# A change to a kernel

A Trainium2 kernel in Tile for eight cores. Each change is traced through the code before it is run; then its result is given, and at the end why.

## The inputs

From the reference program:

~~~python
kernel_name = 'mk_flamingo_gated_d1_seqx_r8_e7659c'
~~~

The reference program's inputs, by name, type and shape, before any split over the cores:

~~~text
x: bfloat16 [8, 256, 128]
ctx_1024: bfloat16 [8, 1601, 128]
mask_SxS2_fk0: bfloat16 [256, 1601]
g_xattn: bfloat16 [1]
g_ffn: bfloat16 [1]
L0_xattn_Wq: bfloat16 [128, 128]
L0_xattn_bq: bfloat16 [128]
L0_xattn_Wk: bfloat16 [128, 128]
L0_xattn_bk: bfloat16 [128]
L0_xattn_Wv: bfloat16 [128, 128]
L0_xattn_bv: bfloat16 [128]
L0_xattn_Wo: bfloat16 [128, 128]
L0_xattn_bo: bfloat16 [128]
L0_ffn_W_fc: bfloat16 [512, 128]
L0_ffn_b_fc: bfloat16 [512]
L0_ffn_A_fc: bfloat16 [16, 128]
L0_ffn_B_fc: bfloat16 [512, 16]
L0_ffn_W_proj: bfloat16 [128, 512]
L0_ffn_b_proj: bfloat16 [128]
L0_ffn_A_proj: bfloat16 [16, 512]
L0_ffn_B_proj: bfloat16 [128, 16]
~~~

## The kernel

This version passes the check below.

~~~python
import ml_dtypes
import numpy as np
import concourse.bass as bass
import concourse.tile as tile
from concourse import mybir
from concourse.libnrt import ArmIdentity, fabric_of
F32 = mybir.dt.float32
BF16 = mybir.dt.bfloat16
ALU = mybir.AluOpType
ACTF = mybir.ActivationFunctionType
AX = mybir.AxisListType
ET = mybir.EngineType
PSUM = bass.MemoryType.PSUM
CORES = ("core_a", "core_b", "hbm")
P = 128
S = 256
D = 128
H = 16
HD = 8
S2 = 1601
W = 400
K0 = S2 - W
NT = 3
LEFT = W - NT * P
EARLY = 1280
KT = (S2 + P - 1) // P
FF = 512
R = 16
MAGIC = 12582912.0
EPS = 1e-5
ARMS = 512
NODE = 128
SCALE = HD ** -0.5
def input_shard_spec():
    return {"x": (CORES, None, None), "ctx_1024": (CORES, None, None)}
def to_rank_zero(arm):
    rank = arm.logical % 8
    node = int(arm) // NODE
    zero = next(a.pa for a in (ArmIdentity(k, n=ARMS) for k in range(node * NODE, (node + 1) * NODE))
                if a.logical == arm.logical - rank)
    me = arm.pa
    mask = fabric_of("TRN2").get_dma_mask(me.rid, int(me.se_id), zero.rid, int(zero.se_id))
    return rank, zero, mask
def kernel(tc, ins, outs):
    nc = tc.nc
    x = ins["x"]
    ctx = ins["ctx_1024"]
    mask = ins["mask_SxS2_fk0"]
    out = outs[0]
    pp = np.arange(P)
    tab = np.zeros((P, H * LEFT + 64), np.float32)
    tab[:, 0:H * LEFT] = np.repeat(pp[:, None] // HD == np.arange(H)[None, :], LEFT, axis=1)
    tab[:, H * LEFT:] = np.repeat(pp[:, None] // LEFT == np.arange(8)[None, :], HD, axis=1)
    table = nc.inline_tensor(tab.astype(ml_dtypes.bfloat16))
    indt = nc.inline_tensor(((pp[:, None] // HD) % 4 == np.arange(4)[None, :]).astype(np.float32))
    with (
        tc.sbuf_pool(name="const", bufs=1) as cp,
        tc.sbuf_pool(name="work", bufs=1) as wp,
        tc.sbuf_pool(name="attn", bufs=6) as ap_,
        tc.tile_pool(name="ps", bufs=2, space=PSUM) as ps,
        tc.tile_pool(name="pm", bufs=2, space=PSUM) as pm,
        tc.tile_pool(name="acc", bufs=1, space=PSUM) as accp,
        tc.manual_schedule(engines={ET.PE, ET.Activation, ET.DVE, ET.Pool, ET.SP}),
    ):
        def big(dtype=F32):
            n = 1024 if dtype == F32 else 2048
            return ps.tile([P, n], dtype, tag="S", name="S")
        def small(dtype=F32):
            n = 512 if dtype == F32 else 1024
            return pm.tile([P, n], dtype, tag="m", name="m")
        def mat(name, src, eng, shape=(P, D)):
            t = wp.tile(list(shape), BF16, name=name)
            eng.dma_start(out=t[:], in_=src)
            return t
        x_sb = mat("x_sb", x[0, :, :].rearrange("(p t) d -> p t d", t=2), nc.sync, (P, 2, D))
        cw = mat("cw", ctx[0, K0:S2, :].rearrange("(p t) d -> p t d", t=5), nc.scalar, (80, 5, D))
        Wk = mat("Wk", ins["L0_xattn_Wk"][:, :], nc.scalar)
        nc.scalar.preload_act_table_set("natural_log_exp_and_others")
        Wq = mat("Wq", ins["L0_xattn_Wq"][:, :], nc.sync)
        bk = mat("bk", ins["L0_xattn_bk"][:].unsqueeze(1), nc.sync, (D, 1))
        bq = mat("bq", ins["L0_xattn_bq"][:].unsqueeze(1), nc.sync, (D, 1))
        wrow = mat("wrow", mask[0:1, K0:S2], nc.sync, (1, W))
        gates = wp.tile([1, 2], BF16, name="gates")
        nc.sync.dma_start(out=gates[:, 0:1], in_=ins["g_xattn"][:].unsqueeze(0))
        nc.sync.dma_start(out=gates[:, 1:2], in_=ins["g_ffn"][:].unsqueeze(0))
        WW = wp.tile([P, 2, FF], BF16, name="WW")
        nc.sync.dma_start(out=WW[:, 0, :].rearrange("p (c d) -> p c d", c=4),
                          in_=ins["L0_ffn_W_fc"][:, :].rearrange("(c p) d -> p c d", p=P))
        nc.sync.dma_start(out=WW[:, 1, :], in_=ins["L0_ffn_W_proj"][:, :])
        Bf = mat("Bf", ins["L0_ffn_B_fc"][:, :].rearrange("(c p) r -> p c r", p=P), nc.sync, (P, 4, R))
        Bp = mat("Bp", ins["L0_ffn_B_proj"][:, :], nc.sync, (P, R))
        bv = mat("bv", ins["L0_xattn_bv"][:].unsqueeze(1), nc.sync, (D, 1))
        Wo = mat("Wo", ins["L0_xattn_Wo"][:, :], nc.sync)
        Af = mat("Af", ins["L0_ffn_A_fc"][:, :], nc.sync, (R, D))
        Ap = mat("Ap", ins["L0_ffn_A_proj"][:, :], nc.sync, (R, FF))
        bo = mat("bo", ins["L0_xattn_bo"][:].unsqueeze(1), nc.sync, (D, 1))
        bp = mat("bp", ins["L0_ffn_b_proj"][:].unsqueeze(0), nc.sync, (1, D))
        bf = mat("bf", ins["L0_ffn_b_fc"][:].unsqueeze(0), nc.sync, (1, FF))
        M3 = wp.tile([P, 3, S2], BF16, name="M3")
        nc.sync.dma_start(out=M3[:, 0:2, :], in_=mask[:, :].rearrange("(p t) k -> p t k", t=2))
        nc.sync.dma_start(out=M3[0:P - 1, 2, :], in_=mask[:, :].rearrange("(p t) k -> p t k", t=2)[1:P, 0, :])
        nc.sync.dma_start(out=M3[P - 1:P, 2, :], in_=mask[S - 1:S, :])
        cd = mat("cd", ctx[0, 0:EARLY, :].rearrange("(p t) d -> p t d", p=P), nc.sync, (P, EARLY // P, D))
        dead = wp.tile([120, 11], BF16, name="dead")
        nc.sync.dma_start(out=dead[:], in_=bass.AP(mask.tensor if hasattr(mask, "tensor") else mask, 0, [[10, 120], [1, 11]]))
        ident = cp.tile([P, P], BF16, name="ident")
        nc.gpsimd.memset(ident[:], 0.0)
        nc.gpsimd.affine_select(out=ident[:], in_=ident[:], compare_op=ALU.not_equal, fill=1.0, base=0,
                                pattern=[[-1, P]], channel_multiplier=1)
        ind = cp.tile([P, 4], F32, name="ind")
        nc.gpsimd.dma_start(out=ind[:], in_=indt[:, :])
        Wv = mat("Wv", ins["L0_xattn_Wv"][:, :], nc.gpsimd)
        ct = cp.tile([P, tab.shape[1]], BF16, name="ct")
        nc.gpsimd.dma_start(out=ct[:], in_=table[:, :])
        bm1 = ct[:, 0:H * LEFT].rearrange("p (h k) -> p h k", h=H)
        bm2f = ct[:, H * LEFT:]
        zz = cp.tile([P, S], BF16, name="zz")
        nc.vector.memset(zz[:].bitcast(F32), 0.0)
        ones = cp.tile([1, W], BF16, name="ones")
        nc.vector.memset(ones[:], 1.0)
        epst = cp.tile([P, 1], F32, name="epst")
        nc.vector.memset(epst[:], EPS)
        onef = cp.tile([P, 1], F32, name="onef")
        nc.vector.memset(onef[:], 1.0)
        onesf = cp.tile([2, P], F32, name="onesf")
        nc.vector.memset(onesf[:], 1.0)
        onesv = cp.tile([P, 4, HD], BF16, name="onesv")
        nc.vector.memset(onesv[:], 1.0)
        Vb, Ob = [], []
        for t in range(NT):
            v = cp.tile([P, 4, 160], BF16, name=f"Vb{t}")
            nc.gpsimd.memset(v[:].rearrange("p g c -> p (g c)").bitcast(F32), 0.0)
            Vb.append(v)
            o = cp.tile([P, 160], BF16, name=f"Ob{t}")
            nc.gpsimd.memset(o[:].bitcast(F32), 0.0)
            Ob.append(o)
        identf = cp.tile([P, P], F32, name="identf")
        nc.vector.tensor_copy(identf[:], ident[:])
        CI = cp.tile([P, 2, D], BF16, name="CI")
        nc.vector.tensor_scalar(CI[:, 0, :], ident[:], -1.0 / D, None, op0=ALU.add)
        nc.vector.tensor_copy(CI[:, 1, :], ident[:])
        dscale = cp.tile([P, 3, P], F32, name="dscale")
        for i, v in enumerate((1e30, 1e-5, 0.04)):
            nc.gpsimd.tensor_scalar(dscale[:, i, :], ident[:], v, None, op0=ALU.mult)
        onec = cp.tile([P, 1], BF16, name="onec")
        nc.gpsimd.memset(onec[:], 1.0)
        good = wp.tile([P, 20], BF16, name="good")
        nc.gpsimd.memset(good[:], 1.0)
        every = wp.tile([P, 7, 2, D], BF16, name="every")
        nc.gpsimd.memset(every[:].rearrange("p r t d -> p (r t d)").bitcast(F32), 0.0)
        accV = accp.tile([P, 512], F32, name="accV")
        accS = accp.tile([P, 512], F32, name="accS")
        def warm(n, o, acc=False, cols=S):
            for i in range(n):
                nc.tensor.matmul(o[:, 0:cols], zz[:, 0:P], zz[:, 0:cols], start=not acc, stop=not acc)
        warm(8, accS)
        warm(4, accS, cols=P)
        def ln_stats(src, tag, bias=None):
            st = wp.tile([P, 2, 6], F32, name="st" + tag)
            mvv = wp.tile([P, 2, 2], F32, name="mvv" + tag)
            rs = wp.tile([P, 2, 1], F32, name="rs" + tag)
            for t in range(2):
                nc.vector.bn_stats(st[:, t, :], src[:, t, :])
            for t in range(2):
                nc.vector.bn_aggr(mvv[:, t, :], st[:, t, :])
            nc.scalar.activation(rs[:], mvv[:, :, 1:2], ACTF.Ln, bias=epst[:])
            if bias is None:
                nc.scalar.activation(rs[:], rs[:], ACTF.Exp, scale=-0.5)
            else:
                nc.scalar.activation(rs[:], rs[:], ACTF.Exp, scale=-0.5, bias=bias)
            return mvv, rs
        def ln_apply(dst, src, mvv, rs):
            for t in range(2):
                nc.vector.tensor_scalar(dst[:, t, :], src[:, t, :], mvv[:, t, 0:1], rs[:, t, :],
                                        op0=ALU.subtract, op1=ALU.mult)
        xps = small(BF16)
        for t in range(2):
            nc.tensor.transpose(xps[:, S + t * P:S + (t + 1) * P], x_sb[:, t, :], ident[:])
        cps = small(BF16)
        for t in range(5):
            nc.tensor.transpose(cps[:, t * 80:(t + 1) * 80], cw[:, t, :], ident[0:80, 0:80])
        warm(5, accS, cols=P)
        mvv1, rs1 = ln_stats(x_sb, "1")
        bqk = wp.tile([P, 2], F32, name="bqk")
        nc.gpsimd.tensor_copy(bqk[:, 0:1], bq[:])
        nc.gpsimd.tensor_copy(bqk[:, 1:2], bk[:])
        cT = wp.tile([P, W], BF16, name="cT")
        nc.scalar.copy(cT[:], cps[:, 0:W])
        xn = wp.tile([P, 2, D], BF16, name="xn")
        ln_apply(xn, x_sb, mvv1, rs1)
        for t in range(2):
            nc.tensor.transpose(xps[:, t * P:(t + 1) * P], xn[:, t, :], ident[:])
            warm(1, accS, cols=P)
        nc.tensor.matmul(accV[:, 0:W], Wk[:], cT[:], start=True, stop=True)
        xT = wp.tile([P, S], BF16, name="xT")
        nc.vector.tensor_copy(xT[:], xps[:, 0:S])
        kT = wp.tile([P, W], BF16, name="kT")
        nc.scalar.activation(kT[:, 0:P], accV[:, 0:P], ACTF.Identity, bias=bqk[:, 1:2])
        nc.tensor.matmul(accS[:, 0:S], Wq[:], xT[:], start=True, stop=True)
        kpad = wp.tile([P, 4, W], BF16, name="kpad")
        def keypad(j, lo, hi):
            nc.vector.tensor_scalar(kpad[:, j, lo:hi], kT[:, lo:hi], ind[:, j:j + 1], None, op0=ALU.mult)
        keypad(0, 0, P)
        keypad(1, 0, P)
        qs = wp.tile([P, S], BF16, name="qs")
        nc.scalar.activation(qs[:], accS[:, 0:S], ACTF.Identity, bias=bqk[:, 0:1])
        nc.scalar.activation(kT[:, P:W], accV[:, P:W], ACTF.Identity, bias=bqk[:, 1:2])
        keypad(2, 0, P)
        keypad(3, 0, P)
        wT = wp.tile([1, W], BF16, name="wT")
        nc.gpsimd.tensor_copy(wT[:].rearrange("o (t p) -> o t p", t=5), wrow[:].rearrange("o (p t) -> o t p", t=5))
        wl = wp.tile([1, 8, LEFT], BF16, name="wl")
        nc.gpsimd.tensor_copy(wl[:], wT[:, NT * P:W].unsqueeze(1).to_broadcast([1, 8, LEFT]))
        cTl = wp.tile([P, 8, LEFT], BF16, name="cTl")
        nc.gpsimd.tensor_copy(cTl[:], cT[:, NT * P:W].unsqueeze(1).to_broadcast([P, 8, LEFT]))
        def scores(t, jp, hf):
            s = big()
            for jj in range(2):
                for gi in range(2):
                    r0 = 32 * (2 * hf + gi)
                    nc.tensor.matmul(s[:, gi * 512 + jj * S:gi * 512 + (jj + 1) * S],
                                     kpad[r0:r0 + 32, 2 * jp + jj, t * P:(t + 1) * P], qs[r0:r0 + 32, :],
                                     start=True, stop=True)
            a = ap_.tile([P, 4, S], BF16, name="a")
            nc.scalar.activation(a[:].rearrange("p j q -> p (j q)"), s[:], ACTF.Exp, scale=SCALE)
            return a
        def values(t, jp, aa):
            for jj in range(2):
                j = 2 * jp + jj
                first = t == 0 and j == 0
                for g in range(4):
                    nc.tensor.matmul(accS[32 * g:32 * g + 32, 0:S], Ob[t][:, j * 32:j * 32 + 32],
                                     aa[g // 2][:, (g % 2) * 2 + jj, :], start=first, stop=False,
                                     tile_position=(0, 32 * g))
                for g in range(4):
                    nc.tensor.matmul(accV[32 * g:32 * g + 32, 0:S], Vb[t][:, g, j * 32:j * 32 + 32],
                                     aa[g // 2][:, (g % 2) * 2 + jj, :], start=first, stop=False,
                                     tile_position=(0, 32 * g))
        def scores_left():
            s = big()
            for hf in range(2):
                r0 = 64 * hf
                nc.tensor.matmul(s[:, hf * 512:hf * 512 + S], kblk[r0:r0 + 64, :, :].rearrange("p h k -> p (h k)"),
                                 qs[r0:r0 + 64, :], start=True, stop=True)
            a = ap_.tile([P, 4, S], BF16, name="a")
            nc.scalar.activation(a[:, 0:2, :], s[:].rearrange("p (a q) -> p a q", a=2)[:, :, 0:S], ACTF.Exp,
                                 scale=SCALE)
            return a
        def values_left(a):
            for hf in range(2):
                nc.tensor.matmul(accS[64 * hf:64 * hf + 64, 0:S], OL[:], a[:, hf, :], start=False, stop=True,
                                 tile_position=(0, 64 * hf))
            for hf in range(2):
                nc.tensor.matmul(accV[64 * hf:64 * hf + 64, 0:S], VL[:, hf, :], a[:, hf, :], start=False, stop=True,
                                 tile_position=(0, 64 * hf))
        pairs = [(t, jp) for t in range(NT) for jp in range(2)]
        A = {}
        def sc_(i):
            t, jp = pairs[i // 2]
            A[i] = scores(t, jp, i % 2)
        def va_(p):
            values(*pairs[p], (A[2 * p], A[2 * p + 1]))
        sc_(0)
        for t in range(NT + 1):
            l = wT[:, t * P:(t + 1) * P] if t < NT else wl[:].rearrange("p a b -> p (a b)")
            nc.tensor.matmul(accS[:, 504 + t:505 + t], l, ones[:, 0:1], start=True, stop=True)
        wk = wp.tile([P, NT + 1], F32, name="wk")
        nc.scalar.activation(wk[:], accS[:, 504:504 + NT + 1], ACTF.Exp)
        tg1 = wp.tile([1, 2], F32, name="tg1")
        nc.scalar.activation(tg1[:], gates[:], ACTF.Exp, scale=-2.0)
        vps = small()
        for t in range(NT):
            nc.tensor.matmul(vps[:, t * P:(t + 1) * P], cT[:, t * P:(t + 1) * P], Wv[:], start=True, stop=True)
        nc.tensor.matmul(vps[:, NT * P:(NT + 1) * P], cTl[:].rearrange("p a b -> p (a b)"), Wv[:],
                         start=True, stop=True)
        sc_(1)
        warm(7, accV)
        def buildv(t):
            nc.vector.tensor_scalar(Ob[t][:].rearrange("p (j c) -> p j c", c=40)[:, :, 0:HD], onesv[:],
                                    wk[:, t:t + 1], None, op0=ALU.mult)
            nc.vector.tensor_scalar(Vb[t][:].rearrange("p g (j c) -> p g j c", c=40)[:, :, :, 0:HD],
                                    vps[:, t * P:(t + 1) * P].rearrange("p (g j d) -> p g j d", g=4, j=4),
                                    wk[:, t:t + 1], None, op0=ALU.mult)
        keypad(0, P, W)
        keypad(1, P, W)
        xraw = wp.tile([P, S], BF16, name="xraw")
        nc.vector.tensor_copy(xraw[:], xps[:, S:2 * S])
        buildv(0)
        for j in range(2, 4):
            nc.gpsimd.tensor_scalar(kpad[:, j, P:W], kT[:, P:W], ind[:, j:j + 1], None, op0=ALU.mult)
        mx = wp.tile([P, 2], F32, name="mx")
        for i in range(2):
            nc.vector.tensor_reduce(mx[:, i:i + 1], WW[:, i, :], axis=AX.X, op=ALU.max, apply_absolute_value=True)
        buildv(1)
        buildv(2)
        VL = wp.tile([P, 2, 64], BF16, name="VL")
        OL = wp.tile([P, 64], BF16, name="OL")
        for hf in range(2):
            nc.vector.scalar_tensor_tensor(VL[:, hf, :], vps[:, NT * P + hf * 64:NT * P + hf * 64 + 64],
                                           wk[:, NT:NT + 1], bm2f, op0=ALU.mult, op1=ALU.mult)
        nc.vector.tensor_scalar(OL[:], bm2f, wk[:, NT:NT + 1], None, op0=ALU.mult)
        nc.vector.tensor_scalar(tg1[:], tg1[:], 1.0, None, op0=ALU.add)
        nc.vector.reciprocal(tg1[:], tg1[:])
        nc.vector.tensor_scalar(tg1[:], tg1[:], 2.0, -1.0, op0=ALU.mult, op1=ALU.add)
        kblk = wp.tile([P, 8, LEFT], BF16, name="kblk")
        kl = kT[:, NT * P:W]
        for hf in range(2):
            r0 = hf * 64
            nc.gpsimd.tensor_tensor(kblk[r0:r0 + 64, :, :],
                                    kl[r0:r0 + 64, :].unsqueeze(1).to_broadcast([64, 8, LEFT]),
                                    bm1[r0:r0 + 64, hf * 8:hf * 8 + 8, :], op=ALU.mult)
        dm = wp.tile([P, 2 * S2], BF16, name="dm")
        nc.gpsimd.tensor_tensor(dm[:], M3[:, 0:2, :].rearrange("p t k -> p (t k)"),
                                M3[:, 1:3, :].rearrange("p t k -> p (t k)"), op=ALU.subtract)
        nc.gpsimd.tensor_scalar(good[:, 1:5], wk[:], 7.0, None, op0=ALU.is_le)
        nc.gpsimd.tensor_scalar(good[0:120, 5:16], dead[:], -1e8, None, op0=ALU.is_le)
        nc.gpsimd.tensor_scalar(good[:, 18:19], bqk[:, 0:1], 100.0, None, op0=ALU.is_le)
        nc.gpsimd.tensor_scalar(good[:, 19:20], bqk[:, 0:1], -100.0, None, op0=ALU.is_ge)
        sc_(2)
        warm(3, accV)
        sc_(3)
        va_(0)
        sc_(4)
        ms = small()
        nc.tensor.transpose(ms[0:2, 320:448], mx[:], identf[:])
        mr = wp.tile([2, 1], F32, name="mr")
        nc.vector.tensor_reduce(mr[:], ms[0:2, 320:448], axis=AX.X, op=ALU.max)
        dg = wp.tile([2, 2], F32, name="dg")
        nc.vector.tensor_scalar(dg[:], identf[0:2, 0:2], mr[:], None, op0=ALU.mult)
        TW = small(BF16)
        for i in range(2):
            for c in range(4):
                nc.tensor.transpose(TW[:, i * FF + c * P:i * FF + (c + 1) * P], WW[:, i, c * P:(c + 1) * P], ident[:])
        sc_(5)
        nc.tensor.matmul(ms[:, 448:450], onesf[:], dg[:], start=True, stop=True)
        nc.tensor.matmul(ms[:, 450:452], onesf[0:1, :], tg1[:], start=True, stop=True)
        va_(1)
        sc = wp.tile([P, 4], F32, name="sc")
        nc.vector.tensor_scalar(sc[:, 0:2], ms[:, 448:450], 1.0 / 127.0, None, op0=ALU.mult)
        nc.vector.tensor_copy(sc[:, 2:4], ms[:, 450:452])
        isc = wp.tile([P, 2], F32, name="isc")
        nc.vector.reciprocal(isc[:], sc[:, 0:2])
        tmp = wp.tile([P, 2, FF], F32, name="tmp")
        for i in range(2):
            nc.vector.tensor_scalar(tmp[:, i, :], TW[:, i * FF:(i + 1) * FF], isc[:, i:i + 1], MAGIC,
                                    op0=ALU.mult, op1=ALU.add)
        sc_(6)
        bps = ms[:, 0:320].bitcast(BF16)
        for c in range(4):
            nc.tensor.transpose(bps[0:R, c * P:(c + 1) * P], Bf[:, c, :], ident[:])
        nc.tensor.transpose(bps[0:R, 512:512 + P], Bp[:], ident[:])
        nc.tensor.matmul(ms[:, 456:457], Wo[:], bv[:], start=True, stop=True)
        BT = wp.tile([R, FF + P], BF16, name="BT")
        nc.vector.tensor_scalar(BT[:, 0:FF], bps[0:R, 0:FF], isc[0:R, 0:1], 2.0, op0=ALU.mult, op1=ALU.mult)
        nc.vector.tensor_scalar(BT[:, FF:], bps[0:R, FF:FF + P], isc[0:R, 1:2], 2.0, op0=ALU.mult, op1=ALU.mult)
        bof = wp.tile([P, 1], F32, name="bof")
        nc.vector.tensor_tensor(bof[:], ms[:, 456:457], bo[:], op=ALU.add)
        bo2 = wp.tile([P, 1], BF16, name="bo2")
        nc.vector.tensor_tensor(bo2[:], bof[:], sc[:, 2:3], op=ALU.mult)
        sc_(7)
        va_(2)
        warm(1, accV, acc=True)
        WoX = wp.tile([P, 2, D], BF16, name="WoX")
        wmean = wp.tile([P, 1], F32, name="wmean")
        nc.vector.tensor_reduce(wmean[:], Wo[:], axis=AX.X, op=ALU.add)
        nc.vector.tensor_scalar(wmean[:], wmean[:], 1.0 / D, None, op0=ALU.mult)
        nc.vector.tensor_scalar(WoX[:, 0, :], Wo[:], wmean[:], sc[:, 2:3], op0=ALU.subtract, op1=ALU.mult)
        nc.vector.tensor_scalar(WoX[:, 1, :], Wo[:], sc[:, 2:3], None, op0=ALU.mult)
        bp2 = wp.tile([1, D], BF16, name="bp2")
        nc.gpsimd.tensor_scalar(bp2[:], bp[:], isc[0:1, 1:2], None, op0=ALU.mult)
        sg = wp.tile([P, 1], F32, name="sg")
        nc.gpsimd.tensor_tensor(sg[:], sc[:, 1:2], sc[:, 3:4], op=ALU.mult)
        lnsc = wp.tile([P, 1], F32, name="lnsc")
        nc.vector.tensor_scalar(tmp[:, 0, :], tmp[:, 0, :], MAGIC + 127.0, MAGIC - 128.0, op0=ALU.min, op1=ALU.max)
        sc_(8)
        WT = []
        for i in range(2):
            f = small()
            for c in range(4):
                if i == 0:
                    nc.tensor.matmul(f[:, c * P:(c + 1) * P], Af[:], BT[:, c * P:(c + 1) * P], start=True, stop=True)
                else:
                    nc.tensor.matmul(f[:, c * P:(c + 1) * P], Ap[:, c * P:(c + 1) * P], BT[:, FF:FF + P],
                                     start=True, stop=True)
            w = wp.tile([P, FF], BF16, name=f"WT{i}")
            if i == 1:
                nc.vector.tensor_scalar(tmp[:, 1, :], tmp[:, 1, :], MAGIC + 127.0, MAGIC - 128.0, op0=ALU.min,
                                        op1=ALU.max)
            nc.vector.scalar_tensor_tensor(w[:], tmp[:, i, :], -MAGIC, f[:], op0=ALU.add, op1=ALU.add)
            WT.append(w)
            if i == 0:
                sc_(9)
                nc.scalar.activation(lnsc[:], sc[:, 0:1], ACTF.Ln)
                va_(3)
                warm(1, accV, acc=True)
                sc_(10)
        WfT, WpT = WT
        sc_(11)
        va_(4)
        warm(1, accV, acc=True)
        aL = scores_left()
        va_(5)
        values_left(aL)
        halves = [slice(t * P, (t + 1) * P) for t in range(2)]
        def normalise(cT2):
            rec = wp.tile([P, S], F32, name="rec")
            for h in halves:
                nc.scalar.activation(rec[:, h], accS[:, h], ACTF.Ln)
            for h in halves:
                nc.scalar.activation(rec[:, h], rec[:, h], ACTF.Exp, scale=-1.0)
            for h in halves:
                nc.vector.tensor_tensor(cT2[:, h], accV[:, h], rec[:, h], op=ALU.mult)
        def finish(cT2, y, sfx, fill):
            x1p = big()
            for t in range(2):
                o = x1p[:, t * 512:t * 512 + S]
                nc.tensor.matmul(o, xraw[:, halves[t]], CI[:].rearrange("p a d -> p (a d)"), start=True, stop=False)
                nc.tensor.matmul(o, bo2[:].to_broadcast([P, P]), CI[:].rearrange("p a d -> p (a d)"), start=False,
                                 stop=False)
            for t in range(2):
                nc.tensor.matmul(x1p[:, t * 512:t * 512 + S], cT2[:, halves[t]], WoX[:].rearrange("p a d -> p (a d)"),
                                 start=False, stop=True)
            fill(0)
            hps = big()
            for c in range(4):
                nc.tensor.matmul(hps[:, c * S:(c + 1) * S], bf[:, c * P:(c + 1) * P], ones[:, 0:S],
                                 start=(c % 2 == 0), stop=False)
            yps = small()
            for t in range(2):
                nc.tensor.matmul(yps[:, t * S:t * S + D], ones[:, 0:P], bp2[:], start=(t == 0), stop=False)
            sq = wp.tile([P, 2, D], F32, name="sq" + sfx)
            ssq = wp.tile([P, 2], F32, name="ssq" + sfx)
            rs2 = wp.tile([P, 2], F32, name="rs2" + sfx)
            nc.scalar.activation(sq[:, 0, :], x1p[:, 0:D], ACTF.Square, accum_out=ssq[:, 0:1])
            nc.scalar.activation(sq[:, 1, :], x1p[:, 512:512 + D], ACTF.Square, accum_out=ssq[:, 1:2])
            nc.scalar.activation(rs2[:], ssq[:], ACTF.Ln, scale=1.0 / D, bias=epst[:])
            nc.scalar.activation(rs2[:], rs2[:], ACTF.Exp, scale=-0.5, bias=lnsc[:])
            nc.scalar.preload_act_table_set("gelu_and_others")
            xn2 = wp.tile([P, 2, D], BF16, name="xn2" + sfx)
            fill(1)
            xps2 = small(BF16)
            for t in range(2):
                nc.vector.tensor_scalar(xn2[:, t, :], x1p[:, t * 512:t * 512 + D], rs2[:, t:t + 1], None, op0=ALU.mult)
            for t in range(2):
                nc.tensor.transpose(xps2[:, t * P:(t + 1) * P], xn2[:, t, :], ident[:])
            xT2 = wp.tile([P, S], BF16, name="xT2" + sfx)
            nc.vector.tensor_copy(xT2[:], xps2[:, 0:S])
            x1 = wp.tile([P, 2, D], F32, name="x1" + sfx)
            nc.vector.tensor_copy(x1[:], x1p[:].rearrange("p (t a d) -> p t a d", t=2, a=4)[:, :, 1, :])
            hT = wp.tile([P, 4, S], BF16, name="hT" + sfx)
            for c in range(4):
                nc.tensor.matmul(hps[:, c * S:(c + 1) * S], WfT[:, c * P:(c + 1) * P], xT2[:], start=False,
                                 stop=(c % 2 == 1))
            for c in range(2):
                nc.scalar.activation(hT[:, 2 * c:2 * c + 2, :].rearrange("p c q -> p (c q)"),
                                     hps[:, c * 512:(c + 1) * 512], ACTF.Gelu)
            fill(2)
            for c2 in range(2):
                for t in range(2):
                    o = yps[:, t * S:t * S + D]
                    for c in (2 * c2, 2 * c2 + 1):
                        nc.tensor.matmul(o, hT[:, c, t * P:(t + 1) * P], WpT[:, c * P:(c + 1) * P], start=False,
                                         stop=(c == 3 and t == 1))
            for t in range(2):
                nc.vector.scalar_tensor_tensor(y[:, t, :], yps[:, t * S:t * S + D], sg[:], x1[:, t, :], op0=ALU.mult,
                                               op1=ALU.add)
        res = wp.tile([P, 4], F32, name="res")
        tot = wp.tile([1, 2], F32, name="tot")
        flagt = wp.tile([1, 1], mybir.dt.int32, name="flagt")
        flag = []
        def checks(stage):
            if stage == 0:
                gram = small()
                n = EARLY // P
                for i in range(n):
                    nc.tensor.matmul(gram[:, P:2 * P], cd[:, i, :], cd[:, i, :], start=(i == 0), stop=False)
                for w in (Wq, Wk):
                    nc.tensor.matmul(gram[:, 2 * P:3 * P], w[:], w[:], start=False, stop=False)
                cols = list(range(0, 2 * S2 - P, P)) + [2 * S2 - P]
                for c in cols:
                    nc.tensor.matmul(gram[:, 0:P], dm[:, c:c + P], dm[:, c:c + P], start=False, stop=(c == cols[-1]))
                junk = wp.tile([P, 3 * P], F32, name="junk")
                nc.vector.tensor_reduce(res[:, 1:2], accS[:, 0:S], axis=AX.X, op=ALU.max)
                nc.vector.tensor_reduce(res[:, 2:3], accS[:, 0:S], axis=AX.X, op=ALU.min)
                nc.vector.scalar_tensor_tensor(junk[:], gram[:, 0:3 * P], 1.0, dscale[:].rearrange("p a d -> p (a d)"),
                                               op0=ALU.mult, op1=ALU.mult, accum_out=res[:, 0:1])
                nc.gpsimd.tensor_scalar(good[:, 0:1], res[:, 0:1], 1.0, None, op0=ALU.is_le)
                nc.gpsimd.tensor_scalar(good[:, 16:17], res[:, 1:2], 2.0 ** 60, None, op0=ALU.is_le)
                nc.gpsimd.tensor_scalar(good[:, 17:18], res[:, 2:3], 2.0 ** -60, None, op0=ALU.is_ge)
            elif stage == 1:
                cnt = small()
                nc.tensor.matmul(cnt[0:1, 0:20], onec[:], good[:], start=True, stop=False)
                nc.tensor.matmul(cnt[0:1, 32:36], onef[:], wk[:], start=False, stop=True)
                nc.vector.tensor_reduce(tot[:, 0:1], cnt[0:1, 0:20], axis=AX.X, op=ALU.add)
                nc.vector.tensor_reduce(tot[:, 1:2], cnt[0:1, 32:36], axis=AX.X, op=ALU.add)
                nc.vector.tensor_scalar(tot[:, 1:2], tot[:, 1:2], 0.9, None, op0=ALU.is_ge)
                nc.vector.scalar_tensor_tensor(tot[:, 0:1], tot[:, 0:1], 20 * P - 0.5, tot[:, 1:2], op0=ALU.is_ge,
                                               op1=ALU.mult)
                nc.vector.tensor_scalar(flagt[:], tot[:, 0:1], 0.5, None, op0=ALU.is_lt)
            else:
                flag.append(nc.values_load(flagt[:], min_val=0, max_val=1,
                                           skip_runtime_bounds_check_because="a comparison gives 0 or 1"))
        def whole_attention(cT3):
            nc.scalar.preload_act_table_set("natural_log_exp_and_others")
            ca = wp.tile([P, KT, D], BF16, name="ca")
            nc.sync.dma_start(out=ca[:, 0:KT - 1, :], in_=ctx[0, 0:(KT - 1) * P, :].rearrange("(c p) d -> p c d", p=P))
            nc.sync.dma_start(out=ca[0:S2 - (KT - 1) * P, KT - 1, :], in_=ctx[0, (KT - 1) * P:, :])
            n = [min(P, S2 - c * P) for c in range(KT)]
            cTa = wp.tile([P, S2], BF16, name="cTa")
            kTa = wp.tile([P, S2], BF16, name="kTa")
            va = wp.tile([P, KT, D], BF16, name="va")
            for c0 in (0, 8):
                o = small(BF16)
                cs = range(c0, min(c0 + 8, KT))
                for c in cs:
                    nc.tensor.transpose(o[:, (c - c0) * P:(c - c0) * P + n[c]], ca[0:n[c], c, :], ident[0:n[c], 0:n[c]])
                w = sum(n[c] for c in cs)
                nc.vector.tensor_copy(cTa[:, c0 * P:c0 * P + w], o[:, 0:w])
            for c0 in range(0, S2, 512):
                o = small()
                w = min(512, S2 - c0)
                nc.tensor.matmul(o[:, 0:w], Wk[:], cTa[:, c0:c0 + w], start=True, stop=True)
                nc.vector.tensor_scalar(kTa[:, c0:c0 + w], o[:, 0:w], bqk[:, 1:2], None, op0=ALU.add)
            for c in range(KT):
                o = small()
                nc.tensor.matmul(o[0:n[c], 0:D], cTa[:, c * P:c * P + n[c]], Wv[:], start=True, stop=True)
                nc.vector.tensor_copy(va[0:n[c], c, :], o[0:n[c], 0:D])
            mk = wp.tile([P, S2], BF16, name="mk")
            qh = wp.tile([P, P], BF16, name="qh")
            sa = wp.tile([P, S2], F32, name="sa")
            pa = wp.tile([P, S2], BF16, name="pa")
            pT = wp.tile([P, KT, P], BF16, name="pT")
            st = wp.tile([P, 2], F32, name="st")
            cq = wp.tile([P, D], BF16, name="cq")
            for t in range(2):
                nc.vector.tensor_scalar(mk[:], M3[:, t, :], -3e38, None, op0=ALU.max)
                for h in range(H):
                    nc.vector.tensor_scalar(qh[:], qs[:, halves[t]], bm1[:, h, 0:1], None, op0=ALU.mult)
                    for c0 in range(0, S2, 1024):
                        o = big()
                        e = min(1024, S2 - c0)
                        for b in range(0, e, 512):
                            w = min(512, e - b)
                            nc.tensor.matmul(o[:, b:b + w], qh[:], kTa[:, c0 + b:c0 + b + w], start=True, stop=True)
                        nc.vector.scalar_tensor_tensor(sa[:, c0:c0 + e], o[:, 0:e], SCALE, mk[:, c0:c0 + e],
                                                       op0=ALU.mult, op1=ALU.add)
                    nc.vector.tensor_reduce(st[:, 0:1], sa[:], axis=AX.X, op=ALU.max, negate=True)
                    nc.scalar.activation(pa[:], sa[:], ACTF.Exp, bias=st[:, 0:1], accum_out=st[:, 1:2])
                    nc.vector.reciprocal(st[:, 1:2], st[:, 1:2])
                    for c0 in (0, 8):
                        o = small(BF16)
                        cs = range(c0, min(c0 + 8, KT))
                        for c in cs:
                            nc.tensor.transpose(o[0:n[c], (c - c0) * P:(c - c0 + 1) * P], pa[:, c * P:c * P + n[c]],
                                                ident[:])
                        full = [c for c in cs if n[c] == P]
                        nc.vector.tensor_copy(pT[:, c0:c0 + len(full), :].rearrange("p c q -> p (c q)"),
                                              o[:, 0:len(full) * P])
                        if len(full) < len(cs):
                            c = cs[-1]
                            nc.vector.tensor_copy(pT[0:n[c], c, :], o[0:n[c], (c - c0) * P:(c - c0 + 1) * P])
                    for c in range(KT):
                        nc.tensor.matmul(accV[:, 0:HD], pT[0:n[c], c, :], va[0:n[c], c, h * HD:(h + 1) * HD],
                                         start=(c == 0), stop=(c == KT - 1))
                    nc.vector.tensor_scalar(cq[:, h * HD:(h + 1) * HD], accV[:, 0:HD], st[:, 1:2], None, op0=ALU.mult)
                o = small(BF16)
                nc.tensor.transpose(o[:, 0:P], cq[:], ident[:])
                nc.vector.tensor_copy(cT3[:, halves[t]], o[:, 0:P])
        cT2 = wp.tile([P, S], BF16, name="cT2")
        y = wp.tile([P, 2, D], BF16, name="y")
        normalise(cT2)
        finish(cT2, y, "", checks)
        with tc.If(flag[0], preferred_fallthrough_block=False):
            cT3 = wp.tile([P, S], BF16, name="cT3")
            whole_attention(cT3)
            finish(cT3, y, "w", lambda stage: None)
        with tc.collective(replica_groups=[list(range(8))], shared_outs=[every[:]], sems=1) as cc:
            masks = [to_rank_zero(ArmIdentity(k, n=ARMS)) for k in range(8)]
            total = sum(m.bit_count() for rank, _, m in masks if rank)
            for arm in tc.SwitchCoreId([ET.Pool], n=ARMS):
                rank, zero, mask = to_rank_zero(arm)
                if rank:
                    cc.remote_dma(every[:, rank - 1, :, :], y[:], remote_sem=cc.sems[0], pid=zero.pnc,
                                  routing_id=zero.rid, dma_engine_mask=mask)
                else:
                    cc.wait_entry_barrier(synchronizes=[every[:]])
                    cc.wait_inc(cc.sems[0], total, acquire=[every[:]])
        ov = out[:, :, :].rearrange("r (p t) d -> p r t d", t=2)
        nc.scalar.dma_start(out=ov[:, 0, :, :], in_=y[:])
        nc.sync.dma_start(out=ov[:, 1:8, :, :], in_=every[:])
~~~

## The check

Each version is built for the chip and then run in the instruction-level simulator with its race detector on. The run must end, and the outputs must be finite and agree with the reference within bounds. A version can fail by a data race, a semaphore race, a deadlock, NaN or inf, wrong values, a read of memory that it has not written, or a refusal by the build. The simulator fills memory that was never written with NaN and refuses most reads of bytes that still belong to an earlier tile. Tile gives a tile its slot at its first write; tiles of one tag take their slots in the order in which the code first writes them, while other ready work may be reordered; a deadlock over slots is found when the kernel is built.

## Change 1, to the kernel above

~~~diff
--- before.py
+++ after.py
@@ -22,6 +22,7 @@
 K0 = S2 - W
 NT = 3
 LEFT = W - NT * P
+SP2 = S2 + 1
 EARLY = 1280
 KT = (S2 + P - 1) // P
 FF = 512
@@ -96,10 +97,10 @@
         bo = mat("bo", ins["L0_xattn_bo"][:].unsqueeze(1), nc.sync, (D, 1))
         bp = mat("bp", ins["L0_ffn_b_proj"][:].unsqueeze(0), nc.sync, (1, D))
         bf = mat("bf", ins["L0_ffn_b_fc"][:].unsqueeze(0), nc.sync, (1, FF))
-        M3 = wp.tile([P, 3, S2], BF16, name="M3")
-        nc.sync.dma_start(out=M3[:, 0:2, :], in_=mask[:, :].rearrange("(p t) k -> p t k", t=2))
-        nc.sync.dma_start(out=M3[0:P - 1, 2, :], in_=mask[:, :].rearrange("(p t) k -> p t k", t=2)[1:P, 0, :])
-        nc.sync.dma_start(out=M3[P - 1:P, 2, :], in_=mask[S - 1:S, :])
+        M3 = wp.tile([P, 3, SP2], BF16, name="M3")
+        nc.sync.dma_start(out=M3[:, 0:2, 0:S2], in_=mask[:, :].rearrange("(p t) k -> p t k", t=2))
+        nc.sync.dma_start(out=M3[0:P - 1, 2, 0:S2], in_=mask[:, :].rearrange("(p t) k -> p t k", t=2)[1:P, 0, :])
+        nc.sync.dma_start(out=M3[P - 1:P, 2, 0:S2], in_=mask[S - 1:S, :])
         cd = mat("cd", ctx[0, 0:EARLY, :].rearrange("(p t) d -> p t d", p=P), nc.sync, (P, EARLY // P, D))
         dead = wp.tile([120, 11], BF16, name="dead")
         nc.sync.dma_start(out=dead[:], in_=bass.AP(mask.tensor if hasattr(mask, "tensor") else mask, 0, [[10, 120], [1, 11]]))
@@ -139,9 +140,6 @@
         CI = cp.tile([P, 2, D], BF16, name="CI")
         nc.vector.tensor_scalar(CI[:, 0, :], ident[:], -1.0 / D, None, op0=ALU.add)
         nc.vector.tensor_copy(CI[:, 1, :], ident[:])
-        dscale = cp.tile([P, 3, P], F32, name="dscale")
-        for i, v in enumerate((1e30, 1e-5, 0.04)):
-            nc.gpsimd.tensor_scalar(dscale[:, i, :], ident[:], v, None, op0=ALU.mult)
         onec = cp.tile([P, 1], BF16, name="onec")
         nc.gpsimd.memset(onec[:], 1.0)
         good = wp.tile([P, 20], BF16, name="good")
@@ -285,20 +283,19 @@
         keypad(1, P, W)
         xraw = wp.tile([P, S], BF16, name="xraw")
         nc.vector.tensor_copy(xraw[:], xps[:, S:2 * S])
-        buildv(0)
+        for t in range(NT):
+            buildv(t)
         for j in range(2, 4):
             nc.gpsimd.tensor_scalar(kpad[:, j, P:W], kT[:, P:W], ind[:, j:j + 1], None, op0=ALU.mult)
-        mx = wp.tile([P, 2], F32, name="mx")
-        for i in range(2):
-            nc.vector.tensor_reduce(mx[:, i:i + 1], WW[:, i, :], axis=AX.X, op=ALU.max, apply_absolute_value=True)
-        buildv(1)
-        buildv(2)
         VL = wp.tile([P, 2, 64], BF16, name="VL")
         OL = wp.tile([P, 64], BF16, name="OL")
         for hf in range(2):
             nc.vector.scalar_tensor_tensor(VL[:, hf, :], vps[:, NT * P + hf * 64:NT * P + hf * 64 + 64],
                                            wk[:, NT:NT + 1], bm2f, op0=ALU.mult, op1=ALU.mult)
         nc.vector.tensor_scalar(OL[:], bm2f, wk[:, NT:NT + 1], None, op0=ALU.mult)
+        mx = wp.tile([P, 2], F32, name="mx")
+        for i in range(2):
+            nc.vector.tensor_reduce(mx[:, i:i + 1], WW[:, i, :], axis=AX.X, op=ALU.max, apply_absolute_value=True)
         nc.vector.tensor_scalar(tg1[:], tg1[:], 1.0, None, op0=ALU.add)
         nc.vector.reciprocal(tg1[:], tg1[:])
         nc.vector.tensor_scalar(tg1[:], tg1[:], 2.0, -1.0, op0=ALU.mult, op1=ALU.add)
@@ -309,9 +306,10 @@
             nc.gpsimd.tensor_tensor(kblk[r0:r0 + 64, :, :],
                                     kl[r0:r0 + 64, :].unsqueeze(1).to_broadcast([64, 8, LEFT]),
                                     bm1[r0:r0 + 64, hf * 8:hf * 8 + 8, :], op=ALU.mult)
-        dm = wp.tile([P, 2 * S2], BF16, name="dm")
-        nc.gpsimd.tensor_tensor(dm[:], M3[:, 0:2, :].rearrange("p t k -> p (t k)"),
-                                M3[:, 1:3, :].rearrange("p t k -> p (t k)"), op=ALU.subtract)
+        dscale = cp.tile([P, 3, P], F32, name="dscale")
+        for i, v in enumerate((1e30, 1e-5, 0.04)):
+            nc.gpsimd.tensor_scalar(dscale[:, i, :], ident[:], v, None, op0=ALU.mult)
+        nc.gpsimd.memset(M3[:, :, S2:], 0.0)
         nc.gpsimd.tensor_scalar(good[:, 1:5], wk[:], 7.0, None, op0=ALU.is_le)
         nc.gpsimd.tensor_scalar(good[0:120, 5:16], dead[:], -1e8, None, op0=ALU.is_le)
         nc.gpsimd.tensor_scalar(good[:, 18:19], bqk[:, 0:1], 100.0, None, op0=ALU.is_le)
@@ -321,45 +319,44 @@
         sc_(3)
         va_(0)
         sc_(4)
+        TW = small(BF16)
+        for i in range(2):
+            for c in range(4):
+                nc.tensor.transpose(TW[:, i * FF + c * P:i * FF + (c + 1) * P], WW[:, i, c * P:(c + 1) * P], ident[:])
+        sc_(5)
         ms = small()
         nc.tensor.transpose(ms[0:2, 320:448], mx[:], identf[:])
         mr = wp.tile([2, 1], F32, name="mr")
         nc.vector.tensor_reduce(mr[:], ms[0:2, 320:448], axis=AX.X, op=ALU.max)
         dg = wp.tile([2, 2], F32, name="dg")
         nc.vector.tensor_scalar(dg[:], identf[0:2, 0:2], mr[:], None, op0=ALU.mult)
-        TW = small(BF16)
-        for i in range(2):
-            for c in range(4):
-                nc.tensor.transpose(TW[:, i * FF + c * P:i * FF + (c + 1) * P], WW[:, i, c * P:(c + 1) * P], ident[:])
-        sc_(5)
+        va_(1)
+        sc_(6)
         nc.tensor.matmul(ms[:, 448:450], onesf[:], dg[:], start=True, stop=True)
         nc.tensor.matmul(ms[:, 450:452], onesf[0:1, :], tg1[:], start=True, stop=True)
-        va_(1)
+        bps = ms[:, 0:320].bitcast(BF16)
+        for c in range(4):
+            nc.tensor.transpose(bps[0:R, c * P:(c + 1) * P], Bf[:, c, :], ident[:])
+        nc.tensor.transpose(bps[0:R, 512:512 + P], Bp[:], ident[:])
+        nc.tensor.matmul(ms[:, 456:457], Wo[:], bv[:], start=True, stop=True)
         sc = wp.tile([P, 4], F32, name="sc")
         nc.vector.tensor_scalar(sc[:, 0:2], ms[:, 448:450], 1.0 / 127.0, None, op0=ALU.mult)
         nc.vector.tensor_copy(sc[:, 2:4], ms[:, 450:452])
         isc = wp.tile([P, 2], F32, name="isc")
         nc.vector.reciprocal(isc[:], sc[:, 0:2])
+        BT = wp.tile([R, FF + P], BF16, name="BT")
+        nc.vector.tensor_scalar(BT[:, 0:FF], bps[0:R, 0:FF], isc[0:R, 0:1], 2.0, op0=ALU.mult, op1=ALU.mult)
+        nc.vector.tensor_scalar(BT[:, FF:], bps[0:R, FF:FF + P], isc[0:R, 1:2], 2.0, op0=ALU.mult, op1=ALU.mult)
         tmp = wp.tile([P, 2, FF], F32, name="tmp")
         for i in range(2):
             nc.vector.tensor_scalar(tmp[:, i, :], TW[:, i * FF:(i + 1) * FF], isc[:, i:i + 1], MAGIC,
                                     op0=ALU.mult, op1=ALU.add)
-        sc_(6)
-        bps = ms[:, 0:320].bitcast(BF16)
-        for c in range(4):
-            nc.tensor.transpose(bps[0:R, c * P:(c + 1) * P], Bf[:, c, :], ident[:])
-        nc.tensor.transpose(bps[0:R, 512:512 + P], Bp[:], ident[:])
-        nc.tensor.matmul(ms[:, 456:457], Wo[:], bv[:], start=True, stop=True)
-        BT = wp.tile([R, FF + P], BF16, name="BT")
-        nc.vector.tensor_scalar(BT[:, 0:FF], bps[0:R, 0:FF], isc[0:R, 0:1], 2.0, op0=ALU.mult, op1=ALU.mult)
-        nc.vector.tensor_scalar(BT[:, FF:], bps[0:R, FF:FF + P], isc[0:R, 1:2], 2.0, op0=ALU.mult, op1=ALU.mult)
         bof = wp.tile([P, 1], F32, name="bof")
         nc.vector.tensor_tensor(bof[:], ms[:, 456:457], bo[:], op=ALU.add)
         bo2 = wp.tile([P, 1], BF16, name="bo2")
         nc.vector.tensor_tensor(bo2[:], bof[:], sc[:, 2:3], op=ALU.mult)
         sc_(7)
         va_(2)
-        warm(1, accV, acc=True)
         WoX = wp.tile([P, 2, D], BF16, name="WoX")
         wmean = wp.tile([P, 1], F32, name="wmean")
         nc.vector.tensor_reduce(wmean[:], Wo[:], axis=AX.X, op=ALU.add)
@@ -392,12 +389,13 @@
                 sc_(9)
                 nc.scalar.activation(lnsc[:], sc[:, 0:1], ACTF.Ln)
                 va_(3)
-                warm(1, accV, acc=True)
                 sc_(10)
+        dm = wp.tile([P, 2 * SP2], BF16, name="dm")
+        m3 = M3[:].rearrange("p t k -> p (t k)")
+        nc.vector.tensor_tensor(dm[:], m3[:, 0:2 * SP2], m3[:, SP2:], op=ALU.subtract)
         WfT, WpT = WT
         sc_(11)
         va_(4)
-        warm(1, accV, acc=True)
         aL = scores_left()
         va_(5)
         values_left(aL)
@@ -437,7 +435,6 @@
             nc.scalar.activation(rs2[:], rs2[:], ACTF.Exp, scale=-0.5, bias=lnsc[:])
             nc.scalar.preload_act_table_set("gelu_and_others")
             xn2 = wp.tile([P, 2, D], BF16, name="xn2" + sfx)
-            fill(1)
             xps2 = small(BF16)
             for t in range(2):
                 nc.vector.tensor_scalar(xn2[:, t, :], x1p[:, t * 512:t * 512 + D], rs2[:, t:t + 1], None, op0=ALU.mult)
@@ -454,45 +451,50 @@
             for c in range(2):
                 nc.scalar.activation(hT[:, 2 * c:2 * c + 2, :].rearrange("p c q -> p (c q)"),
                                      hps[:, c * 512:(c + 1) * 512], ACTF.Gelu)
-            fill(2)
+            fill(1)
             for c2 in range(2):
                 for t in range(2):
                     o = yps[:, t * S:t * S + D]
                     for c in (2 * c2, 2 * c2 + 1):
                         nc.tensor.matmul(o, hT[:, c, t * P:(t + 1) * P], WpT[:, c * P:(c + 1) * P], start=False,
                                          stop=(c == 3 and t == 1))
+            fill(2)
             for t in range(2):
                 nc.vector.scalar_tensor_tensor(y[:, t, :], yps[:, t * S:t * S + D], sg[:], x1[:, t, :], op0=ALU.mult,
                                                op1=ALU.add)
         res = wp.tile([P, 4], F32, name="res")
         tot = wp.tile([1, 2], F32, name="tot")
         flagt = wp.tile([1, 1], mybir.dt.int32, name="flagt")
-        flag = []
+        flag, gram = [], []
+        cols = list(range(0, 2 * SP2 - P, P)) + [2 * SP2 - P]
+        def sums(part):
+            if part == 0:
+                gram.append(small())
+                n = EARLY // P
+                for i in range(n):
+                    nc.tensor.matmul(gram[0][:, P:2 * P], cd[:, i, :], cd[:, i, :], start=(i == 0), stop=False)
+                for w in (Wq, Wk):
+                    nc.tensor.matmul(gram[0][:, 2 * P:3 * P], w[:], w[:], start=False, stop=False)
+            for c in cols[0:4] if part == 0 else cols[4:]:
+                nc.tensor.matmul(gram[0][:, 0:P], dm[:, c:c + P], dm[:, c:c + P], start=False, stop=(c == cols[-1]))
         def checks(stage):
             if stage == 0:
-                gram = small()
-                n = EARLY // P
-                for i in range(n):
-                    nc.tensor.matmul(gram[:, P:2 * P], cd[:, i, :], cd[:, i, :], start=(i == 0), stop=False)
-                for w in (Wq, Wk):
-                    nc.tensor.matmul(gram[:, 2 * P:3 * P], w[:], w[:], start=False, stop=False)
-                cols = list(range(0, 2 * S2 - P, P)) + [2 * S2 - P]
-                for c in cols:
-                    nc.tensor.matmul(gram[:, 0:P], dm[:, c:c + P], dm[:, c:c + P], start=False, stop=(c == cols[-1]))
+                sums(1)
                 junk = wp.tile([P, 3 * P], F32, name="junk")
                 nc.vector.tensor_reduce(res[:, 1:2], accS[:, 0:S], axis=AX.X, op=ALU.max)
                 nc.vector.tensor_reduce(res[:, 2:3], accS[:, 0:S], axis=AX.X, op=ALU.min)
-                nc.vector.scalar_tensor_tensor(junk[:], gram[:, 0:3 * P], 1.0, dscale[:].rearrange("p a d -> p (a d)"),
+                nc.vector.scalar_tensor_tensor(junk[:], gram[0][:, 0:3 * P], 1.0,
+                                               dscale[:].rearrange("p a d -> p (a d)"),
                                                op0=ALU.mult, op1=ALU.mult, accum_out=res[:, 0:1])
-                nc.gpsimd.tensor_scalar(good[:, 0:1], res[:, 0:1], 1.0, None, op0=ALU.is_le)
                 nc.gpsimd.tensor_scalar(good[:, 16:17], res[:, 1:2], 2.0 ** 60, None, op0=ALU.is_le)
                 nc.gpsimd.tensor_scalar(good[:, 17:18], res[:, 2:3], 2.0 ** -60, None, op0=ALU.is_ge)
+                nc.gpsimd.tensor_scalar(good[:, 0:1], res[:, 0:1], 1.0, None, op0=ALU.is_le)
             elif stage == 1:
-                cnt = small()
-                nc.tensor.matmul(cnt[0:1, 0:20], onec[:], good[:], start=True, stop=False)
-                nc.tensor.matmul(cnt[0:1, 32:36], onef[:], wk[:], start=False, stop=True)
-                nc.vector.tensor_reduce(tot[:, 0:1], cnt[0:1, 0:20], axis=AX.X, op=ALU.add)
-                nc.vector.tensor_reduce(tot[:, 1:2], cnt[0:1, 32:36], axis=AX.X, op=ALU.add)
+                cnt = accS[0:1, 0:64]
+                nc.tensor.matmul(cnt[:, 0:20], onec[:], good[:], start=True, stop=False)
+                nc.tensor.matmul(cnt[:, 32:36], onef[:], wk[:], start=False, stop=True)
+                nc.vector.tensor_reduce(tot[:, 0:1], cnt[:, 0:20], axis=AX.X, op=ALU.add)
+                nc.vector.tensor_reduce(tot[:, 1:2], cnt[:, 32:36], axis=AX.X, op=ALU.add)
                 nc.vector.tensor_scalar(tot[:, 1:2], tot[:, 1:2], 0.9, None, op0=ALU.is_ge)
                 nc.vector.scalar_tensor_tensor(tot[:, 0:1], tot[:, 0:1], 20 * P - 0.5, tot[:, 1:2], op0=ALU.is_ge,
                                                op1=ALU.mult)
@@ -533,7 +535,7 @@
             st = wp.tile([P, 2], F32, name="st")
             cq = wp.tile([P, D], BF16, name="cq")
             for t in range(2):
-                nc.vector.tensor_scalar(mk[:], M3[:, t, :], -3e38, None, op0=ALU.max)
+                nc.vector.tensor_scalar(mk[:], M3[:, t, 0:S2], -3e38, None, op0=ALU.max)
                 for h in range(H):
                     nc.vector.tensor_scalar(qh[:], qs[:, halves[t]], bm1[:, h, 0:1], None, op0=ALU.mult)
                     for c0 in range(0, S2, 1024):
@@ -568,6 +570,7 @@
                 nc.vector.tensor_copy(cT3[:, halves[t]], o[:, 0:P])
         cT2 = wp.tile([P, S], BF16, name="cT2")
         y = wp.tile([P, 2, D], BF16, name="y")
+        sums(0)
         normalise(cT2)
         finish(cT2, y, "", checks)
         with tc.If(flag[0], preferred_fallthrough_block=False):
~~~

### Trace

1. The diff, hunk by hunk.
 - `SP2 = S2 + 1` = 1602; `M3` goes from [P,3,1601] to [P,3,1602], and its three DMAs write `0:S2`.
 - `dscale` leaves the prologue and reappears later on Pool, beside a new `memset(M3[:, :, S2:], 0.0)`; the Pool `dm` goes.
 - `buildv(0..2)` become adjacent; `mx` moves behind `OL`.
 - `TW` comes before `ms` (PSUM tag "m", two one-bank slots). The `ms` matmuls and the `bps` transposes move before `sc`; `BT` moves before `tmp`.
 - Three `warm(1, accV, acc=True)` calls go.
 - `dm` is now [P,3204], made on DVE after the `WT` loop.
 - `fill(1)` moves behind Gelu, `fill(2)` behind the `yps` matmuls.
 - `sums(part)` splits the gram; `sums(0)` runs before `normalise`.
 - `cnt` becomes a view of `accS`. `mk` reads `0:S2`.

2. Padded mask: are all bytes that `dm` reads written? The DMAs cover columns 0..1600 of blocks 0 and 1 on all partitions, block 2 on partitions 0..126, and block 2 on partition 127. The memset covers column 1601 of all three blocks and 128 partitions. It precedes `nc.vector.tensor_tensor(dm[:], m3[:, 0:2 * SP2], m3[:, SP2:], ...)` in the code, so the dependency is recorded. Nothing is left unwritten.

3. Index arithmetic of `dm`. The flat `m3` has 3*1602 = 4806 elements. The first operand is 0..3203, the second 1602..4805, so both have 3204, equal to `2 * SP2`. Element 0 is block 0 minus block 1 at k=0; element 1601 is pad minus pad = 0; element 1602 is block 1 minus block 2 at k=0; element 3203 is 0 again. The differences match the former ones with two zero columns added. Both inputs start at partition 0, so the quadrant hazard that the Trainium skill gives for VectorE's two SBUF inputs does not arise. The operands are bf16 at even byte offsets, which is legal.

4. Gram columns. `range(0, 3076, 128)` gives 0, 128, ..., 3072, which is 25 entries; 3076 is appended, making 26. The last slice is 3076..3204, in bounds. Part 0 takes 0, 128, 256, 384; part 1 takes 512 to 3076, and `stop` falls on 3076. The last slices overlap (3072..3200 and 3076..3204), which only counts some squares twice, and a zero difference remains zero. The threshold test on `res[:, 0:1]` therefore keeps its meaning.

5. Gram accumulation. The first matmul, on `gram[0][:, P:2 * P]` with `start=(i == 0)`, clears the bits of the bank in all four quadrants. The first write with `start=False` to columns 256..383 and to 0..127 finds clear bits and overwrites; later ones add. Does the split let another group clear this bank? Between part 0 and part 1 PE issues only the `x1p` matmuls, in a "S" tile with its own banks. No other "m" tile is first written before `fill(0)`. The sum survives.

6. Slots of tag "m". First writes go `xps`, `cps`, `vps`, `TW`, `ms`, `f0`, `f1`, `gram`, `yps`, `xps2`.
 - `vps` can follow `cps`, whose last reader is the `cT` copy.
 - `TW` follows `xps`, last read by the `xraw` copy, earlier on DVE.
 - `ms` follows `vps`, last read by the `VL` lines; `buildv(1)` and `buildv(2)` also precede. `mx` is made after `VL`, and the PE transpose of `mx` waits for it in any case.
 - `f0` follows `TW`, last read by `tmp` for i=1. `f1` follows `ms`, last read by `bof`.
 - `gram` follows `f0`, last read by the first `WT`.
 - `yps` follows `f1`, last read by the second `WT`.
 - `xps2` follows `gram`, last read by the `junk` line inside `fill(0)`, which precedes the `xn2` lines on DVE.
 Each release stands earlier in code order than the write that needs it, so the in-order queues do not form a cycle. `cnt` no longer takes a slot while `yps` and `xps2` hold both.

7. The regrouped `ms` bank. `mr` reads `ms[0:2, 320:448]` before `dg` exists, and the PE matmul into 448:450 needs `dg`, so the transposed maxima are consumed. Then 448:450, 450:452, the bf16 view 0:320 and 456:457 are written. Could the `start=True` matmuls or transposes spoil 448:452 before `sc` reads it? The Trainium skill's PSUM page says `first_mm` clears bits, not data, and that a 2-byte transpose writes word pairs where every run is even. The transpose runs are 128 elements, even and aligned, within words 0..319. Columns 448:452 keep their values. DVE's reads are of one bank that PE wrote on another engine; Tile adds the dependency by bank.

8. `BT` before `tmp`. `BT` reads `bps` and `isc`; `isc` comes from `sc` just above. `tmp` reads `TW`, written on PE earlier. The first consumer of `BT` is the `f0` matmul, after `sc_(8)`. All producers precede.

9. Removed warm-ups. They multiply `zz`, which is zero, onto `accV` without `start`, adding zero to columns 0:256. Quadrant bits of these columns were set by the `first` matmuls of `va_(0)`. No consumer depends on the removed calls; the last `accV` writes remain those of `values_left`.

10. `cnt` in `accS`: does anything still need `accS`? Its last readers before the count are the Ln lines of `normalise` on ACT and the two reductions to `res` in `fill(0)`, all before `fill(1)`. `whole_attention` uses only `accV`, and the second `finish` passes a lambda that does nothing. The write-after-read on one tile is tracked. The first count matmul has `start=True` at partition 0, so the bits of quadrant 0 in the whole bank clear; old softmax sums at columns 32:36 are then overwritten rather than added to by the second matmul with `start=False`. The second is fp32 times fp32; if it works in several passes, the first write sets the bits and the others add, as intended. The view is [1,64], and `cnt[:, 32:36]` lies within it.

11. Check stages moved. At `fill(1)` all of `good` is written: columns 0, 16 and 17 by Pool after `res`, 1:5, 5:16, 18 and 19 earlier, with the memset to 1 under partitions 120..127. `flagt` is written by DVE before `fill(2)` issues `values_load`. PE has queued the `yps` matmuls by then; the DVE load sits before the `y` lines, waiting only for DVE's own `flagt`. `flag[0]` exists before `tc.If`. No cycle appears.

12. `dscale` on Pool is written before `junk` by far; the loop rebinding `i` and `v` at kernel level touches no later closure, since `values`, `buildv` and `scores` take parameters. `sums` and `cols` are defined before `sums(0)` runs. `gram[0]` is filled there, before `checks(0)`. `dm` grows 4 bytes and `M3` 6 bytes per partition, so space is not in question.

13. Weighing. No fault followed from any step. The riskiest new access is the count in `accS`, closed by `start=True, stop=False` on its first matmul and by every reader of the sums standing before `fill(1)`. Next is the pad of `M3`, closed by `nc.gpsimd.memset(M3[:, :, S2:], 0.0)`. The forecast is a pass, with some room for a builder rule that the printed lines do not show.

Verdict before the run: it passes the check (chance of passing: 90 in 100).

### Result

The version passed the check.

## Why change 1 passed

A near version deadlocked:

~~~text
concourse.bass_interp.DeadlockException: Deadlock detected!
Tile m_675 (needed by I-678, InstMatmult from kernel.py::442) is waiting for a slot of tag 'm' (without tag= or offset=, a tile's tag is its name) of pool 'pm' (bufs=2); all of that tag's slots are held by m_598, m_663.
If the tiles on a line above must be live at the same time, raise bufs= for their tag or give some of them another tag.
Core 0, ins I-679, InstMatmult from kernel.py::442 deadlocked waiting for instruction I-678, InstMatmult from kernel.py::442 to start in instruction I-679
[cut]
~~~

From that version to this one:

~~~diff
--- before.py
+++ after.py
@@ -491,5 +491,5 @@
                 nc.gpsimd.tensor_scalar(good[:, 0:1], res[:, 0:1], 1.0, None, op0=ALU.is_le)
             elif stage == 1:
-                cnt = gram[0][0:1, 400:]
+                cnt = accS[0:1, 0:64]
                 nc.tensor.matmul(cnt[:, 0:20], onec[:], good[:], start=True, stop=False)
                 nc.tensor.matmul(cnt[:, 32:36], onef[:], wk[:], start=False, stop=True)
~~~

Tile gives a slot at first write, and "m" in pool `pm` has two. After the two `f` tiles, the first writes go `gram`, `yps`, `xps2`, so `xps2` needs the slot that `gram` holds. The weakest place is therefore how long `gram` lives. In the passing version its last access is the `junk` line inside `fill(0)`, which precedes the `xps2` transposes. Line `cnt = accS[0:1, 0:64]` keeps it so: the count goes into a tile of pool `acc`, whose last readers before the count stand in `normalise` and `fill(0)`.

The near version has `cnt = gram[0][0:1, 400:]`. This change also moves `fill(1)` behind Gelu, so `gram` would then be used after the `xps2` transposes. They wait for `gram`'s slot; the count matmuls stand behind them in PE order, and the DVE reductions of `cnt` that would end `gram`'s life need those matmuls. The `xT2` copy, the `WfT` matmuls and Gelu need the transposes too. The message says that `m_675` waits while `m_598` and `m_663` hold both slots. By the hunk headers line 442 is the `xps2` transpose, so `m_675` is `xps2`; the holders are the two tiles of the tag first written just before it, `gram` and `yps`. The rule comes from the stated behaviour of Tile and the message. That build gives no program, so nothing reaches a chip.

In `accS`, `start=True` on the first count matmul clears the bank's bits in the written quadrant, by the Trainium skill's PSUM page, so columns 32:36 are overwritten.

The trace in hindsight. The forecast was right. Step 6 decided it: `gram` is last read by `junk` in `fill(0)`, so `xps2` gets its slot; step 10 covered reuse of `accS`. One clause of step 6 is false: "while `yps` and `xps2` hold both". At `fill(1)` the `xT2` copy, `xps2`'s only reader, already stands earlier in the code, so only `yps` must still be live there. Step 11 guessed at the engine behind `values_load` ("The DVE load"); no printed line shows it. Step 1 is wrong that the `ms` matmuls "move before `sc`": those into 448:450 and 450:452 already stood before it and now come later, behind `va_(1)` and `sc_(6)`; only the one into 456:457 and the `bps` transposes cross it. Step 9's "the last `accV` writes" holds only outside the `tc.If`, since `whole_attention` writes `accV` again. Recounted and correct: 26 gram columns with last slice 3076 to 3204, `dm` of 3204 elements, growth of 4 and 6 bytes. The pass settles for the simulator the doubt about the pad of `M3`, since here the DVE subtraction into `dm` reads the pad, and that read of unwritten memory would have failed the run. It does not by itself prove the values of the split accumulation or of the multi-pass fp32 count: they only set `flag`, and a flag wrongly raised sends the run into `whole_attention`, which computes the attention in full.

To carry over. When a check stage moves later and its result shares a rotating PSUM tile, list the tag's first writes and confirm that the tile's last access still precedes the write that needs its slot.
